# Reordering of the "sage" chunk pipeline on the tensor, scalar and vector engines, with its cross-engine waits

A Trainium2 kernel in raw Bass, reviewed for correctness before it was run.

## The reference

~~~python
import numpy as np
import jax
import jax.numpy as jnp
def _softmax(x, axis=-1):
    return jax.nn.softmax(x, axis=axis)
def _gelu(x):
    return jax.nn.gelu(x, approximate=True)
def _silu(x):
    return jax.nn.silu(x)
def _sigmoid(x):
    return jax.nn.sigmoid(x)
def _layernorm(x, axis=-1, eps=1e-05):
    m = jnp.mean(x, axis=axis, keepdims=True)
    v = jnp.var(x, axis=axis, keepdims=True)
    return (x - m) / jnp.sqrt(v + eps)
def _scatter_add(tgt, idx, src, axis=0):
    return tgt.at[idx].add(src)
def _segment_sum(src, seg, n):
    return jax.ops.segment_sum(src, seg, n)
kernel_name = 'mk_gnn_preln_d4_gnn_r32_b2fad2'
def setup_inputs(seed: int=0):
    np.random.seed(seed)
    _w = jnp.asarray
    def _rec_inputs():
        import jax
        import jax.numpy as jnp
        _gk = jax.random.key(seed)
        x = -0.000202 + 1 * jax.random.normal(jax.random.fold_in(_gk, 1), (3125, 128), jnp.float32)
        src = jax.random.randint(jax.random.fold_in(_gk, 2), (50000,), 0, 3125, jnp.int32)
        dst = jax.random.randint(jax.random.fold_in(_gk, 3), (50000,), 0, 3125, jnp.int32)
        _o = jnp.argsort(dst, stable=True)
        src = src[_o]
        dst = dst[_o]
        edge_attr_16 = 0.000254156 + 0.999948 * jax.random.normal(jax.random.fold_in(_gk, 13), (50000, 16), jnp.float32)
        edge_type_500 = jax.random.randint(jax.random.fold_in(_gk, 15), (50000,), 0, 500, jnp.int32)
        return (x, src, dst, edge_attr_16, edge_type_500)
    x, src, dst, edge_attr_16, edge_type_500 = _rec_inputs()
    def _L0_gnn_setup():
        import jax, jax.numpy as jnp
        import numpy as np
        N, E, D_IN, D_H, D_E, L = (50000, 25000, 128, 128, 16, 3)
        LN_EPS = 1e-05
        key = jax.random.key(seed)
        ks = jax.random.split(key, 8)
        x = jax.random.normal(ks[0], (N, D_IN), jnp.float32)
        edge_index = jax.random.randint(ks[1], (2, E), 0, N, jnp.int32)
        edge_attr = jax.random.normal(ks[2], (E, D_E), jnp.float32)
        s = lambda d: 1.0 / np.sqrt(d)
        lin_w = jax.random.normal(ks[3], (L, D_IN, D_H), jnp.float32) * s(D_IN)
        edge_w1 = jax.random.normal(ks[4], (L, D_E, D_H), jnp.float32) * s(D_E)
        edge_b1 = jnp.zeros((L, D_H), jnp.float32)
        edge_w2 = jax.random.normal(ks[5], (L, D_H, D_H), jnp.float32) * s(D_H)
        edge_b2 = jnp.zeros((L, D_H), jnp.float32)
        bias = jnp.zeros((L, D_H), jnp.float32)
        ln_w = jnp.ones((L, D_H), jnp.float32)
        ln_b = jnp.zeros((L, D_H), jnp.float32)
        return dict(x=x, edge_attr=edge_attr, lin_w=lin_w, edge_w1=edge_w1, edge_b1=edge_b1, edge_w2=edge_w2, edge_b2=edge_b2, bias=bias, ln_w=ln_w, ln_b=ln_b, edge_index=edge_index)
    _L0_gnn_all = _L0_gnn_setup()
    _L0_gnn_in = {k: v for k, v in _L0_gnn_all.items() if k in ('lin_w', 'edge_w1', 'edge_b1', 'edge_w2', 'edge_b2', 'bias', 'ln_w', 'ln_b')}
    del _L0_gnn_all
    def _L1_gnn_setup():
        import jax, jax.numpy as jnp
        import numpy as np
        N_NODES = 50000
        N_EDGES = 18750
        D = 128
        D_OUT = 128
        key = jax.random.key(seed)
        ks = jax.random.split(key, 6)
        features = jax.random.normal(ks[0], (N_NODES, D), dtype=jnp.float32)
        edge_index = jax.random.randint(ks[1], (2, N_EDGES), 0, N_NODES, dtype=jnp.int64)
        def xavier(k, shape):
            gain = float(np.sqrt(2.0))
            fan_out, fan_in = shape
            bound = gain * float(np.sqrt(6.0 / (fan_in + fan_out)))
            return jax.random.uniform(k, shape, jnp.float32, -bound, bound)
        W_neigh = xavier(ks[2], (D, D))
        b_neigh = jnp.zeros((D,), jnp.float32)
        W_edge = xavier(ks[3], (D, 2 * D))
        b_edge = jnp.zeros((D,), jnp.float32)
        W_lin = xavier(ks[4], (D_OUT, 2 * D))
        b_lin = jnp.zeros((D_OUT,), jnp.float32)
        return {'features': features, 'edge_index': edge_index, 'W_neigh': W_neigh, 'b_neigh': b_neigh, 'W_edge': W_edge, 'b_edge': b_edge, 'W_lin': W_lin, 'b_lin': b_lin}
    _L1_gnn_all = _L1_gnn_setup()
    _L1_gnn_in = {k: v for k, v in _L1_gnn_all.items() if k in ('W_neigh', 'b_neigh', 'W_edge', 'b_edge', 'W_lin', 'b_lin')}
    del _L1_gnn_all
    def _L2_gnn_setup():
        import jax, jax.numpy as jnp
        import numpy as np
        N_NODES = 3125
        N_EDGES = 18750
        D = 128
        EPS = 1e-05
        def _linear_params(key, d_in, d_out):
            kw, kb = jax.random.split(key)
            bound = 1.0 / np.sqrt(d_in)
            w = jax.random.uniform(kw, (d_in, d_out), minval=-bound, maxval=bound, dtype=jnp.float32)
            b = jax.random.uniform(kb, (d_out,), minval=-bound, maxval=bound, dtype=jnp.float32)
            return (w, b)
        def _layernorm(h, gamma, beta):
            mu = jnp.mean(h, axis=-1, keepdims=True)
            var = jnp.mean(jnp.square(h - mu), axis=-1, keepdims=True)
            return (h - mu) * jax.lax.rsqrt(var + EPS) * gamma + beta
        key = jax.random.key(seed)
        ks = jax.random.split(key, 6)
        x = jax.random.normal(ks[0], (N_NODES, D), dtype=jnp.float32)
        edge_index = jax.random.randint(ks[1], (2, N_EDGES), 0, N_NODES, dtype=jnp.int32)
        w_m1, b_m1 = _linear_params(ks[2], 2 * D, D)
        w_m2, b_m2 = _linear_params(ks[3], D, D)
        w_u1, b_u1 = _linear_params(ks[4], 2 * D, D)
        w_u2, b_u2 = _linear_params(ks[5], D, D)
        gamma = jnp.ones((D,), dtype=jnp.float32)
        beta = jnp.zeros((D,), dtype=jnp.float32)
        return {'x': x, 'edge_index': edge_index, 'w_m1': w_m1, 'b_m1': b_m1, 'w_m2': w_m2, 'b_m2': b_m2, 'w_u1': w_u1, 'b_u1': b_u1, 'w_u2': w_u2, 'b_u2': b_u2, 'gamma': gamma, 'beta': beta}
    _L2_gnn_all = _L2_gnn_setup()
    _L2_gnn_in = {k: v for k, v in _L2_gnn_all.items() if k in ('w_m1', 'b_m1', 'w_m2', 'b_m2', 'w_u1', 'b_u1', 'w_u2', 'b_u2', 'gamma', 'beta')}
    del _L2_gnn_all
    def _L3_gnn_setup():
        import jax, jax.numpy as jnp
        import numpy as np
        N_NODES = 50000
        N_EDGES = 18750
        N_RELS = 500
        D = 128
        key = jax.random.key(seed)
        ks = jax.random.split(key, 8)
        h = jax.random.normal(ks[0], (N_NODES, D), dtype=jnp.float32)
        norm = jax.random.uniform(ks[1], (N_NODES, 1), dtype=jnp.float32)
        rel_emb = jax.random.normal(ks[2], (N_RELS, D), dtype=jnp.float32)
        lim = np.sqrt(6.0 / (D + D)) * np.sqrt(2.0)
        W_neighbor = jax.random.uniform(ks[3], (D, D), dtype=jnp.float32, minval=-lim, maxval=lim)
        loop_weight = jax.random.uniform(ks[4], (D, D), dtype=jnp.float32, minval=-lim, maxval=lim)
        edge_src = jax.random.randint(ks[5], (N_EDGES,), 0, N_NODES, dtype=jnp.int64 if jax.config.jax_enable_x64 else jnp.int32)
        edge_dst = jax.random.randint(ks[6], (N_EDGES,), 0, N_NODES, dtype=edge_src.dtype)
        edge_type = jax.random.randint(ks[7], (N_EDGES,), 0, N_RELS, dtype=edge_src.dtype)
        return {'h': h, 'norm': norm, 'rel_emb': rel_emb, 'W_neighbor': W_neighbor, 'loop_weight': loop_weight, 'edge_src': edge_src, 'edge_dst': edge_dst, 'edge_type': edge_type}
    _L3_gnn_all = _L3_gnn_setup()
    _L3_gnn_in = {k: v for k, v in _L3_gnn_all.items() if k in ('rel_emb', 'W_neighbor', 'loop_weight')}
    del _L3_gnn_all
    return {'x': x, 'src': src, 'dst': dst, 'edge_attr_16': edge_attr_16, 'edge_type_500': edge_type_500, 'L0_gnn_lin_w': _L0_gnn_in['lin_w'], 'L0_gnn_edge_w1': _L0_gnn_in['edge_w1'], 'L0_gnn_edge_b1': _L0_gnn_in['edge_b1'], 'L0_gnn_edge_w2': _L0_gnn_in['edge_w2'], 'L0_gnn_edge_b2': _L0_gnn_in['edge_b2'], 'L0_gnn_bias': _L0_gnn_in['bias'], 'L0_gnn_ln_w': _L0_gnn_in['ln_w'], 'L0_gnn_ln_b': _L0_gnn_in['ln_b'], 'L1_gnn_W_neigh': _L1_gnn_in['W_neigh'], 'L1_gnn_b_neigh': _L1_gnn_in['b_neigh'], 'L1_gnn_W_edge': _L1_gnn_in['W_edge'], 'L1_gnn_b_edge': _L1_gnn_in['b_edge'], 'L1_gnn_W_lin': _L1_gnn_in['W_lin'], 'L1_gnn_b_lin': _L1_gnn_in['b_lin'], 'L2_gnn_w_m1': _L2_gnn_in['w_m1'], 'L2_gnn_b_m1': _L2_gnn_in['b_m1'], 'L2_gnn_w_m2': _L2_gnn_in['w_m2'], 'L2_gnn_b_m2': _L2_gnn_in['b_m2'], 'L2_gnn_w_u1': _L2_gnn_in['w_u1'], 'L2_gnn_b_u1': _L2_gnn_in['b_u1'], 'L2_gnn_w_u2': _L2_gnn_in['w_u2'], 'L2_gnn_b_u2': _L2_gnn_in['b_u2'], 'L2_gnn_gamma': _L2_gnn_in['gamma'], 'L2_gnn_beta': _L2_gnn_in['beta'], 'L3_gnn_rel_emb': _L3_gnn_in['rel_emb'], 'L3_gnn_W_neighbor': _L3_gnn_in['W_neighbor'], 'L3_gnn_loop_weight': _L3_gnn_in['loop_weight']}
def reference(x, src, dst, edge_attr_16, edge_type_500, L0_gnn_lin_w, L0_gnn_edge_w1, L0_gnn_edge_b1, L0_gnn_edge_w2, L0_gnn_edge_b2, L0_gnn_bias, L0_gnn_ln_w, L0_gnn_ln_b, L1_gnn_W_neigh, L1_gnn_b_neigh, L1_gnn_W_edge, L1_gnn_b_edge, L1_gnn_W_lin, L1_gnn_b_lin, L2_gnn_w_m1, L2_gnn_b_m1, L2_gnn_w_m2, L2_gnn_b_m2, L2_gnn_w_u1, L2_gnn_b_u1, L2_gnn_w_u2, L2_gnn_b_u2, L2_gnn_gamma, L2_gnn_beta, L3_gnn_rel_emb, L3_gnn_W_neighbor, L3_gnn_loop_weight):
    import jax
    import jax.numpy as jnp
    def _L0_gnn_ref(x, edge_attr, lin_w, edge_w1, edge_b1, edge_w2, edge_b2, bias, ln_w, ln_b, edge_index):
        import jax, jax.numpy as jnp
        import numpy as np
        N, E, D_IN, D_H, D_E, L = (50000, 25000, 128, 128, 16, 3)
        LN_EPS = 1e-05
        row, col = (edge_index[0], edge_index[1])
        n = x.shape[0]
        deg = jax.ops.segment_sum(jnp.ones(row.shape, x.dtype), col, num_segments=n)
        dis = jnp.where(deg > 0, jax.lax.rsqrt(jnp.maximum(deg, 1e-30)), 0.0)
        w = dis[row] * dis[col]
        h = x
        for l in range(L):
            hx = h @ lin_w[l]
            ea = jax.nn.relu(edge_attr @ edge_w1[l] + edge_b1[l]) @ edge_w2[l] + edge_b2[l]
            msg = hx[row] * w[:, None] + ea
            out = jax.ops.segment_sum(msg, col, num_segments=n) + bias[l]
            mu = out.mean(-1, keepdims=True)
            var = ((out - mu) ** 2).mean(-1, keepdims=True)
            h = jax.nn.relu((out - mu) * jax.lax.rsqrt(var + LN_EPS) * ln_w[l] + ln_b[l])
        return h
    def _L1_gnn_ref(features, edge_index, W_neigh, b_neigh, W_edge, b_edge, W_lin, b_lin):
        import jax, jax.numpy as jnp
        import numpy as np
        N_NODES = 50000
        N_EDGES = 18750
        D = 128
        D_OUT = 128
        n = features.shape[0]
        dst = edge_index[0]
        src = edge_index[1]
        h = features @ W_neigh.T + b_neigh
        h_src = h[src]
        edge_feats = jnp.abs(h[dst] - h_src)
        new_h = jnp.concatenate([h_src, edge_feats], axis=-1) @ W_edge.T + b_edge
        seg_sum = jax.ops.segment_sum(new_h, dst, num_segments=n)
        cnt = jax.ops.segment_sum(jnp.ones((dst.shape[0],), jnp.float32), dst, num_segments=n)[:, None]
        s = (h + seg_sum) / jnp.maximum(cnt, 1.0)
        z = jnp.concatenate([features, s], axis=-1) @ W_lin.T + b_lin
        return z
    def _L2_gnn_ref(x, edge_index, w_m1, b_m1, w_m2, b_m2, w_u1, b_u1, w_u2, b_u2, gamma, beta):
        import jax, jax.numpy as jnp
        import numpy as np
        N_NODES = 3125
        N_EDGES = 18750
        D = 128
        EPS = 1e-05
        def _linear_params(key, d_in, d_out):
            kw, kb = jax.random.split(key)
            bound = 1.0 / np.sqrt(d_in)
            w = jax.random.uniform(kw, (d_in, d_out), minval=-bound, maxval=bound, dtype=jnp.float32)
            b = jax.random.uniform(kb, (d_out,), minval=-bound, maxval=bound, dtype=jnp.float32)
            return (w, b)
        def _layernorm(h, gamma, beta):
            mu = jnp.mean(h, axis=-1, keepdims=True)
            var = jnp.mean(jnp.square(h - mu), axis=-1, keepdims=True)
            return (h - mu) * jax.lax.rsqrt(var + EPS) * gamma + beta
        row, col = (edge_index[0], edge_index[1])
        m_in = jnp.concatenate([x[row], x[col]], axis=-1)
        m = jax.nn.relu(m_in @ w_m1 + b_m1) @ w_m2 + b_m2
        agg = jax.ops.segment_sum(m, col, num_segments=x.shape[0])
        u_in = jnp.concatenate([x, agg], axis=-1)
        h = jax.nn.relu(u_in @ w_u1 + b_u1) @ w_u2 + b_u2
        return _layernorm(h, gamma, beta) + x
    def _L3_gnn_ref(h, norm, rel_emb, W_neighbor, loop_weight, edge_src, edge_dst, edge_type):
        import jax, jax.numpy as jnp
        import numpy as np
        N_NODES = 50000
        N_EDGES = 18750
        N_RELS = 500
        D = 128
        loop_message = h @ loop_weight
        relation = rel_emb[edge_type]
        node = h[edge_src]
        msg = (node + relation) @ W_neighbor
        agg = jax.ops.segment_sum(msg, edge_dst, num_segments=h.shape[0])
        node_repr = agg * norm
        node_repr = jax.nn.relu(node_repr + loop_message)
        return node_repr
    edge_index = jnp.stack([src, dst])
    deg = jnp.maximum(jax.ops.segment_sum(jnp.ones(dst.shape, jnp.float32), dst, num_segments=3125), 1.0)
    deg_isqrt = deg ** (-0.5)
    h = jnp.maximum(_layernorm(x, axis=-1), 0.0)
    x = x + _L0_gnn_ref(h, edge_attr_16, L0_gnn_lin_w, L0_gnn_edge_w1, L0_gnn_edge_b1, L0_gnn_edge_w2, L0_gnn_edge_b2, L0_gnn_bias, L0_gnn_ln_w, L0_gnn_ln_b, edge_index)
    h = jnp.maximum(_layernorm(x, axis=-1), 0.0)
    x = x + _L1_gnn_ref(h, edge_index, L1_gnn_W_neigh, L1_gnn_b_neigh, L1_gnn_W_edge, L1_gnn_b_edge, L1_gnn_W_lin, L1_gnn_b_lin)
    h = jnp.maximum(_layernorm(x, axis=-1), 0.0)
    x = x + _L2_gnn_ref(h, edge_index, L2_gnn_w_m1, L2_gnn_b_m1, L2_gnn_w_m2, L2_gnn_b_m2, L2_gnn_w_u1, L2_gnn_b_u1, L2_gnn_w_u2, L2_gnn_b_u2, L2_gnn_gamma, L2_gnn_beta)
    h = jnp.maximum(_layernorm(x, axis=-1), 0.0)
    x = x + _L3_gnn_ref(h, deg_isqrt[:, None], L3_gnn_rel_emb, L3_gnn_W_neighbor, L3_gnn_loop_weight, src, dst, edge_type_500)
    return x
_drawn_inputs = setup_inputs
def setup_inputs(seed=0):
    import zlib
    import numpy as np
    out = dict(_drawn_inputs(seed))
    spreads = {'L0_gnn_edge_b1': (0.0, 0.1),
     'L0_gnn_edge_b2': (0.0, 0.1),
     'L0_gnn_bias': (0.0, 0.8),
     'L0_gnn_ln_w': (1.0, 0.2),
     'L0_gnn_ln_b': (0.0, 0.1),
     'L1_gnn_b_neigh': (0.0, 0.1),
     'L1_gnn_b_edge': (0.0, 0.1),
     'L1_gnn_b_lin': (0.0, 0.1),
     'L2_gnn_gamma': (1.0, 0.2),
     'L2_gnn_beta': (0.0, 0.1)}
    factors = {'L2_gnn_b_u1': 5.495}
    for name, (base, spread) in spreads.items():
        noise = np.random.default_rng([zlib.crc32(name.encode()), seed]).standard_normal(out[name].shape)
        drawn = base * np.exp(spread * noise) if base else spread * noise
        out[name] = jnp.asarray(drawn.astype(out[name].dtype))
    for name, factor in factors.items():
        out[name] = (out[name] * factor).astype(out[name].dtype)
    return out
~~~

## The kernel before

This version passed the check below.

Parts that the change does not touch are left out, as marked.

~~~python
from contextlib import ExitStack
import numpy as np
import concourse.bass as bass
from concourse import mybir
F32 = mybir.dt.float32
I32 = mybir.dt.int32
BF16 = mybir.dt.bfloat16
ALU = mybir.AluOpType
ACT = mybir.ActivationFunctionType
AX = mybir.AxisListType
D = 128
N = 3125
E = 50000
DE = 16
NRELS = 500
LAYERS = 3
EPS = 1e-5
NB = -(-N // 128)
NP = NB * 128
CB = 5
CH = NB // CB
CW = CB * 128
U = 8
H = U // 2
ITERS = -(-E // (128 * U))
TILES = ITERS * U
HALVES = 2 * ITERS
WIN = 128
TB = 4
TR = NRELS // TB
MS = 2 * D + 1
NACC = 4
DUMP = NP
WEIGHTS = ["lin0", "lin1", "lin2", "ew0", "ew1", "ew2", "neigh", "edge_a", "edge_b", "l1_a", "l1_b",
           "m1_a", "m1_b", "m2", "u1_a", "u1_b", "u2", "neighbor", "loop"]
ROWS = ["lnw0", "lnw1", "lnw2", "lnb0", "lnb1", "lnb2", "bias0", "bias1", "bias2", "eb0", "eb1", "eb2",
# ... lines 37 to 54 left out
def build(nc, x_in, src_in, dst_in, typ_in, srcrow_in, dstrow_in, dstgrp_in, ea_in, w_in, w1_in, rows_in, cols_in, rel_in, relblk_in, out):
    ctx = ExitStack()
    with ctx:
        def sb(name, shape, dt=F32):
            return ctx.enter_context(nc.sbuf_tensor(name, shape, dt))
        def sem(name):
            return ctx.enter_context(nc.semaphore(name))
        def dram(name, shape, dt=F32):
            return nc.dram_tensor(name, shape, dt, kind="Internal").ap()
# ... lines 64 to 138 left out
        ps = ctx.enter_context(nc.psum_tensor("ps", [128, 4096], F32))
# ... lines 140 to 176 left out
        W = {n: wts[:, k, :] for k, n in enumerate(WEIGHTS)}
# ... lines 178 to 194 left out
        BANKS = [(k, min(512, NP - k)) for k in range(0, NP, 512)]
        def ln_dve(t):
            return [t + "." + k for k in ("st", "mv", "ve", "r0", "r1", "r2", "r3", "co")]
        def ln_act(t):
            return [t + ".sd", t + ".out"]
        def both(n_lag, m_lag):
            return [(lag, [step]) for pair in zip(ln_dve("n"), ln_dve("m")) for lag, step in zip((n_lag, m_lag), pair)]
        GCN_STEPS = {
            "pe": [(0, ["ta", "mb"]), (2, ["tr", "mm"])],
            "act": [(0, ["sa", "sb"]), (2, ["hT"]), (1, ln_act("n")), (2, ["tab"])],
            "dve": [(1, ["z0", "z1", "z2"]), (2, ["b", "hd"]), (1, ln_dve("n"))],
            "pool": [(2, ["w"]), (0, ["c1", "c2"]), (1, ["cl"])],
        }
        STEPS = {
            "start": {
                "pe": [(1, ["tr", "mm"])],
                "act": [(0, ["xc"] + ln_act("m")), (1, ["hT", "tab"])],
                "dve": [(0, ln_dve("m"))],
            },
            "scale": {"dve": [(0, ["hd"])]},
            "gcn0": GCN_STEPS, "gcn1": GCN_STEPS,
            "gcn2": {
                "pe": [(0, ["ta", "mb"]), (3, ["tr", "mm", "mz"])],
                "act": [(0, ["sa", "sb"]), (3, ["hT"]), (2, ["xw"]), (1, ["n.sd"]), (2, ["m.sd"]), (1, ["n.out"]),
                        (2, ["m.out"]), (3, ["kp"])],
                "dve": [(1, ["z0", "z1", "z2"]), (2, ["b", "xn"])] + both(1, 2) + [(3, ["hn", "zs"])],
                "pool": [(2, ["w"]), (0, ["c1", "c2"]), (1, ["cl"])],
            },
            "sage": {
                "pe": [(1, ["me", "tr", "mz"]), (2, ["tr2", "mp", "mq", "mu"]), (0, ["ta", "tb"])],
                "act": [(1, ["hT"]), (2, ["hT2"]), (1, ["xw", "m.sd"]), (2, ["tp", "us"]), (0, ["sa", "sb"]),
                        (1, ["m.out", "kp"])],
                "dve": [(1, ["c1", "c3"]), (0, ["s2", "cn", "rc"]), (1, ["z0", "xn"] + ln_dve("m")[:3]), (2, ["tq"]),
                        (1, ln_dve("m")[3:])],
                "pool": [(1, ["c0", "c2"]), (0, ["s0", "s1"])],
            },
            "mlp": {
                "pe": [(1, ["my"]), (0, ["ag", "mu"]), (3, ["tr", "ml"])],
                "act": [(0, ["sa"]), (3, ["hT"]), (2, ["xw"]), (1, ["n.sd"]), (2, ["m.sd"]), (0, ["ur"]),
                        (3, ["zs"]), (1, ["n.out"]), (2, ["m.out"])],
                "dve": [(1, ["y"]), (2, ["b", "hb", "xn"])] + both(1, 2)[:2] + [(0, ["ua"])] + both(1, 2)[2:],
                "pool": [(2, ["w"]), (1, ["cl"])],
            },
            "rel": {"pe": [(0, ["mn"])], "act": [(0, ["sa"])], "dve": [(0, ["c0", "c1", "c2"])]},
        }
        PHASES = list(STEPS)
        LAST_LAG = {ph: max(lag for stages in STEPS[ph].values() for lag, _ in stages) for ph in PHASES}
        STEP0 = 32
        done_in = {e: [] for e in ("pe", "act", "dve", "pool")}
        def names_of(e, ph):
            return [n for _, names in STEPS[ph].get(e, []) for n in names]
        def start_of(e, ph):
            return STEP0 + sum((CH + LAST_LAG[p]) * len(names_of(e, p)) for p in PHASES[:PHASES.index(ph)])
        def at(e, ph, c, name, back=0):
            names = names_of(e, ph)
            lag = [lag for lag, stage in STEPS[ph][e] if name in stage][0]
            return c * len(names) + (start_of(e, ph) + names.index(name) + 1 + (lag - back) * len(names))
        def end(e, ph):
            return start_of(e, ph) + (CH + LAST_LAG[ph]) * len(names_of(e, ph))
        step_sem = {"pe": pe_n, "act": act_n, "dve": dve_n, "pool": pool_n}
        def tick(e, ph, name, ins):
            assert name == names_of(e, ph)[len(done_in[e])], (e, ph, name)
            done_in[e].append(name)
            ins.then_inc(step_sem[e], 1)
        def over_chunks(eng, e, ph, *stages):
            names = names_of(e, ph)
            def body(k):
# ... lines 262 to 277 left out
        STORES = {"start": 0, "scale": 1, "gcn0": 1, "gcn1": 1, "gcn2": 1, "sage": 2, "mlp": 1, "rel": 1}
# ... lines 279 to 283 left out
        GRP_CHAIN = 10
        DEG_CHAIN = 25
        DEG_READY = DEG_CHAIN
        PASSES = ["gcn0", "gcn1", "gcn2", "sage", "mlp", "rel"]
        GCN = PASSES[0:3]
        BEFORE = dict(gcn0="scale", gcn1="gcn0", gcn2="gcn1", mlp="gcn2", rel="mlp")
        USED_IN = {
# ... lines 291 to 326 left out
        SHARE = ITERS // CH
# ... lines 328 to 477 left out
        def _(pool):
# ... lines 479 to 542 left out
            for layer in range(LAYERS):
# ... lines 544 to 550 left out
                def bias_terms(c):
# ... lines 552 to 554 left out
                    tick("pool", ph, "c1", pool.tensor_tensor(bt, row(f"eb{layer}"), per_node(deg, c), ALU.mult))
                    pool.wait_ge(pool_n, at("pool", ph, c, "c1"))
                    pool.sem_inc(passed, 1)
                    tick("pool", ph, "c2", pool.tensor_tensor(bt, bt, row(f"bias{layer}"), ALU.add))
# ... lines 559 to 607 left out
            def half_sum(c):
                pool.wait_ge(dve_n, at("dve", "sage", c, "s2", back=1))
                for k in range(2):
                    pool.wait_ge(sm_in[k], c * 32 + 32)
# ... lines 612 to 614 left out
            def bias_counted(c):
                pool.wait_ge(dve_n, at("dve", "sage", c, "s2"))
                pool.wait_ge(dve_n, at("dve", "sage", c, "c3", back=1))
                pool.sem_inc(passed, 1)
                tick("pool", "sage", "c0", pool.tensor_tensor(
# ... lines 620 to 633 left out
        def _(dve):
# ... lines 635 to 672 left out
            def after(ph, c, name):
                dve.wait_ge(dve_n, at("dve", ph, c, name))
            def ln_steps(ph, t, src, written):
                v, sd, y, part, inv, shift = (lns[t][:, k, :] for k in range(6))
                def make_stats(c):
# ... lines 678 to 691 left out
                def invert(c):
                    dve.wait_ge(act_n, at("act", ph, c, t + ".sd"))
                    return dve.reciprocal(y, sd)
                def newton1(c):
# ... lines 696 to 708 left out
                return [lambda c, n=n, make=make: step(ph, n, make(c)) for n, make in zip(ln_dve(t), makers, strict=True)]
            def ln(ph, c, t, src, written=None):
                for run in ln_steps(ph, t, src, written):
                    run(c)
# ... lines 713 to 844 left out
            for layer in range(LAYERS):
# ... lines 846 to 852 left out
                def unite(c):
                    z = acc_rows(0, c)
                    dve.wait_ge(pe_n, at("pe", ph, c, "ta"))
                    dve.wait_ge(act_n, at("act", ph, c, "sa"))
                    step(ph, "z0", dve.tensor_tensor(z, psv(ps_t), per_node(dis, c), ALU.mult))
                    after(ph, c, "z0")
                    dve.wait_ge(pe_n, at("pe", ph, c, "mb"))
                    step(ph, "z1", dve.tensor_tensor(z, z, psv(ps_m), ALU.add))
# ... lines 861 to 864 left out
                def scaled(c):
                    add_bias(ph, c, f"lnb{layer}")
                    dve.wait_ge(pe_n, at("pe", ph, c, "tr", back=1))
                    step(ph, "hd", dve.scalar_tensor_tensor(out=o[:, :, :], in0=hh[:, :, :], scalar=0.0,
                                                            in1=per_node(dis, c), op0=ALU.max, op1=ALU.mult))
                def onto_x(c):
                    add_bias(ph, c, f"lnb{layer}")
                    dve.wait_ge(act_n, at("act", ph, c, "m.out", back=1))
                    step(ph, "xn", dve.scalar_tensor_tensor(out=ta[:, :, :], in0=hh[:, :, :], scalar=0.0,
                                                            in1=x[:, blk(c), :], op0=ALU.max, op1=ALU.add))
                def layer1_parts(c):
                    dve.wait_ge(pe_n, at("pe", ph, c, "mm"))
                    dve.wait_ge(stored, stored_at(ph, c, back=1))
                    dve.wait_ge(act_n, at("act", ph, c, "kp", back=1))
                    step(ph, "hn", dve.tensor_tensor(tb[:, :, :], psv(ps_o), row("b_neigh"), ALU.add))
                    dve.wait_ge(pe_n, at("pe", ph, c, "mz"))
                    step(ph, "zs", dve.tensor_tensor(side[:, blk(c), :], psv(ps_h), row("b_lin"), ALU.add))
                if layer < LAYERS - 1:
                    rows_of_z = ta
                    over_chunks(dve, "dve", ph, unite, scaled, lambda c: ln(ph, c, "n", ta, "z2"))
                else:
                    rows_of_z = z_rows
                    over_chunks(dve, "dve", ph, unite, onto_x,
                                *in_turn(ln_steps(ph, "n", z_rows, "z2"), ln_steps(ph, "m", ta, "xn")), layer1_parts)
            def edge_half(i, hf, prior, windows, last):
                r, tile = slice(hf * H, hf * H + H), i * U + hf * H
# ... lines 891 to 939 left out
            ph = "sage"
            def near_and_far(c):
                dve.wait_ge(pe_n, at("pe", "sage", c, "me"))
                dve.wait_ge(pool_n, at("pool", "sage", c, "c2"))
                step("sage", "c1", dve.tensor_tensor(m_ab, m_ab, psv(ps_o), ALU.add))
                after("sage", c, "c1")
                dve.wait_ge(pe_n, at("pe", "sage", c, "tr", back=1))
                step("sage", "c3", dve.tensor_tensor(o[:, :, :], m_ab,
                                                     rcnt[:, 1, :].unsqueeze(2).to_broadcast([128, CB, D]), ALU.mult))
            def sum_up(c):
                dve.wait_ge(pool_n, at("pool", "sage", c, "s1"))
                dve.wait_ge(pe_n, at("pe", "sage", c, "tb", back=1))
                dve.wait_ge(pool_n, at("pool", "sage", c, "c0", back=1))
                step("sage", "s2", dve.tensor_tensor(summ, pair[:, 0, :, :], pair[:, 1, :, :], ALU.add))
                after("sage", c, "s2")
                step("sage", "cn", dve.tensor_scalar(rcnt[:, 0, :], summ[:, :, 2 * D], 1.0, None, ALU.max))
                after("sage", c, "cn")
                step("sage", "rc", dve.reciprocal(rcnt[:, 1, :], rcnt[:, 0, :]))
            def layer2_parts(c):
                dve.wait_ge(pe_n, at("pe", "sage", c, "mq"))
                dve.wait_ge(stored, stored_at("sage", c, 1, back=1))
                step("sage", "tq", dve.tensor_tensor(m_bb, psv(ps_m), row("b_m1"), ALU.add))
            def sage_out(c):
                dve.wait_ge(pe_n, at("pe", "sage", c, "mz"))
                step("sage", "z0", dve.tensor_tensor(m_cb, side[:, blk(c), :], psv(ps_t), ALU.add))
                after("sage", c, "z0")
                dve.wait_ge(act_n, at("act", "sage", c, "m.out", back=1))
                step("sage", "xn", dve.tensor_tensor(ta[:, :, :], m_cb, x[:, blk(c), :], ALU.add))
                for run in norm_steps[:3]:
                    run(c)
            def norm_end(c):
                for run in norm_steps[3:]:
                    run(c)
            norm_steps = ln_steps("sage", "m", ta, "xn")
            over_chunks(dve, "dve", ph, near_and_far, sum_up, sage_out, layer2_parts, norm_end)
            loads.n += ITERS
            gb0 = ITERS + 1
            with dve.If(unfitting == 0):
                window_pass("mlp", 1, ahead=one_hot_T_half, this=mix_half)
            with dve.Else():
                one_hot_pass((diff[:, 0, 0, :], gb0))
            ph = "mlp"
            def mlp_onto_x(c):
                add_bias("mlp", c, "beta")
                step("mlp", "hb", dve.tensor_tensor(m_cb, hh[:, :, :], keep[:, blk(c), :], ALU.add))
                after("mlp", c, "hb")
                dve.wait_ge(act_n, at("act", "mlp", c, "m.out", back=1))
                step("mlp", "xn", dve.tensor_tensor(tb[:, :, :], m_cb, x[:, blk(c), :], ALU.add))
            def mlp_rows(c):
                dve.wait_ge(pe_n, at("pe", "mlp", c, "my"))
                dve.wait_ge(act_n, at("act", "mlp", c, "n.out", back=1))
                step("mlp", "y", dve.tensor_tensor(o[:, :, :], row("b_u2"), psv(ps_o), ALU.add))
            def mlp_hidden(c):
                dve.wait_ge(pe_n, at("pe", "mlp", c, "mu"))
                dve.wait_ge(act_n, at("act", "mlp", c, "ur", back=1))
                step("mlp", "ua", dve.tensor_tensor(m_a, side_fm[:, nodes(c)], ps_m, ALU.add))
            norms = in_turn(ln_steps(ph, "n", o, "y"), ln_steps(ph, "m", tb, "xn"))
            over_chunks(dve, "dve", ph, mlp_rows, mlp_onto_x, *norms[:2], mlp_hidden, *norms[2:])
            with dve.If(unfitting == 0):
                window_pass("rel", 1, ahead=types_half, with_hot=narrow_half)
            with dve.Else():
                one_hot_pass((zf[:, :], gb0 + TILES))
            ph = "rel"
            def outputs(c):
                dve.wait_ge(pe_n, at("pe", ph, c, "mn"))
                step(ph, "c0", dve.tensor_tensor(o[:, :, :], psv(ps_o), per_node(norm, c), ALU.mult))
                after(ph, c, "c0")
                step(ph, "c1", dve.tensor_tensor(ta[:, :, :], o[:, :, :], side[:, blk(c), :], ALU.add))
                after(ph, c, "c1")
                dve.wait_ge(stored, stored_at(ph, c, back=1))
                step(ph, "c2", dve.scalar_tensor_tensor(out=tb[:, :, :], in0=ta[:, :, :], scalar=0.0,
                                                        in1=x[:, blk(c), :], op0=ALU.max, op1=ALU.add))
            over_chunks(dve, "dve", ph, outputs)
        @block.scalar
        def _(act):
# ... lines 1015 to 1023 left out
            def root(ph, c, t):
                act.wait_ge(dve_n, at("dve", ph, c, t + ".ve"))
                step(ph, t + ".sd", act.activation(lns[t][:, 1, :], lns[t][:, 0, :], ACT.Sqrt))
            def normed(ph, c, t, src, func, again=None, dst=hh):
                act.wait_ge(dve_n, at("dve", ph, c, t + ".co"))
# ... lines 1029 to 1033 left out
                step(ph, t + ".out", last)
            def ln(ph, c, t, src, func, again=None):
                root(ph, c, t)
                normed(ph, c, t, src, func, again)
            def turned(ph, c, name, pe_name, free):
                act.wait_ge(pe_n, at("pe", ph, c, pe_name))
                act.wait_ge(pe_n, free)
                copy(ph, name, hT[:, :], ps_h)
            def new_x(ph, c, rows):
                act.wait_ge(dve_n, at("dve", ph, c, "xn"))
                copy(ph, "xw", x[:, blk(c), :], rows[:, :, :])
            def keep_rows(ph, c, rows):
                copy(ph, "kp", keep[:, blk(c), :], rows[:, :, :])
            def table_out(ph, c):
                act.wait_ge(pe_n, at("pe", ph, c, "mm"))
                act.wait_ge(stored, stored_at(ph, c, back=1))
                copy(ph, "tab", tb[:, :, :].rearrange("p b f -> p (b f)"), ps_o)
            def start_norm(c):
                act.wait_ge(act_n, at("act", "start", c, "m.out", back=1))
                copy("start", "xc", ta[:, :, :], x[:, blk(c), :])
                ln("start", c, "m", ta, ACT.Relu, lambda c: act.wait_ge(pe_n, at("pe", "start", c, "tr", back=1)))
            def first_table(c):
                turned("start", c, "hT", "tr", at("pe", "start", c, "mm", back=1))
                act.wait_ge(pe_n, at("pe", "start", c, "mm"))
                copy("start", "tab", side_fm[:, nodes(c)], ps_o)
            act.wait_ge(in_x, 16)
            over_chunks(act, "act", "start", start_norm, first_table)
            act.wait_ge(dve_c, DEG_CHAIN + 1)
            act.activation(small[:, 1, :], small[:, 0, :], ACT.Sqrt).then_inc(act_c, 1)
# ... lines 1063 to 1087 left out
            for layer in range(LAYERS):
# ... lines 1089 to 1105 left out
                def h_kept(c):
                    act.wait_ge(dve_n, at("dve", ph, c, "hn"))
                    keep_rows(ph, c, tb)
                def sums_of(c):
                    act.wait_ge(full, 1 + fulls.n)
                    act.wait_ge(pe_n, at("pe", ph, c, "ta", back=1))
                    copy(ph, "sa", s_a[:, :], acc[:, 0, nodes(c)])
                    act.wait_ge(pe_n, at("pe", ph, c, "mb", back=1))
                    copy(ph, "sb", s_b[:, :], acc[:, 1, nodes(c)])
                if layer < LAYERS - 1:
                    over_chunks(act, "act", ph, sums_of,
                                lambda c: turned(ph, c, "hT", "tr", at("pe", ph, c, "mm", back=1)),
                                lambda c: ln(ph, c, "n", ta, ACT.Identity,
                                             lambda c: act.wait_ge(dve_n, at("dve", ph, c, "hd", back=1))),
                                lambda c: table_out(ph, c))
                else:
                    over_chunks(act, "act", ph, sums_of,
                                lambda c: turned(ph, c, "hT", "tr", at("pe", ph, c, "mz", back=1)),
                                lambda c: new_x(ph, c, ta), lambda c: root(ph, c, "n"), lambda c: root(ph, c, "m"),
                                lambda c: normed(ph, c, "n", z_rows, ACT.Identity,
                                                 lambda c: act.wait_ge(dve_n, at("dve", ph, c, "xn", back=1))),
                                lambda c: normed(ph, c, "m", ta, ACT.Relu,
                                                 lambda c: act.wait_ge(pe_n, at("pe", ph, c, "tr", back=1)), dst=o),
                                h_kept)
            def edge_half(i, hf, prior, windows):
# ... lines 1131 to 1142 left out
                    act.wait_ge(added[j], i * 32 + 16 * (hf - 1))
                at_ps = 0 if windows else 2048 * hf
                act.activation(sums[:, r, :], ps[:, at_ps:at_ps + 2048].rearrange("p (j f) -> p j f", j=H)[:, :, 0:MS],
                               ACT.Copy).then_inc(summed, 1)
            def sage_pass(windows):
                edge_half(0, 0, False, windows)
                edge_half(0, 1, False, windows)
                with act.Fori(1, ITERS) as i:
                    edge_half(i, 0, True, windows)
                    edge_half(i, 1, True, windows)
            with act.If(unfitting == 0):
                sage_pass(True)
            with act.Else():
                sage_pass(False)
            ph = "sage"
            def sage_parts(c):
                act.wait_ge(pe_n, at("pe", "sage", c, "mp"))
                act.wait_ge(stored, stored_at("sage", c, 0, back=1))
                copy("sage", "tp", tb[:, :, :].rearrange("p b f -> p (b f)"), ps_o)
                act.wait_ge(pe_n, at("pe", "sage", c, "mu"))
                step("sage", "us", act.activation(side_fm[:, nodes(c)], ps_t, ACT.Identity, bias=bu1_col[:, 0:1]))
            def sage_sums(c):
                act.wait_ge(pe_n, at("pe", "sage", c, "ta"))
                act.wait_ge(pe_n, at("pe", "sage", c, "me", back=1))
                copy("sage", "sa", s_a[:, :], ps_t)
                act.wait_ge(pe_n, at("pe", "sage", c, "tb"))
                copy("sage", "sb", s_b[:, :], ps_m)
            def sage_root(c):
                new_x("sage", c, ta)
                root("sage", c, "m")
            def sage_normed(c):
                act.wait_ge(act_n, at("act", "sage", c, "kp", back=1))
                normed("sage", c, "m", ta, ACT.Relu, lambda c: act.wait_ge(pe_n, at("pe", "sage", c, "tr2", back=1)))
                act.wait_ge(act_n, at("act", "sage", c, "m.out"))
                keep_rows("sage", c, hh)
            over_chunks(act, "act", ph,
                        lambda c: turned("sage", c, "hT", "tr", at("pe", "sage", c, "mu", back=2)),
                        lambda c: turned("sage", c, "hT2", "tr2", at("pe", "sage", c, "mz", back=-1)),
                        sage_root, sage_parts, sage_sums, sage_normed)
            with act.If(unfitting == 0):
                relu_halves("mlp")
                sums_are_in("mlp", 1)
            with act.Else():
                acc_cleared("mlp")
                with act.Fori(0, TILES) as t:
                    relus.enter(t, 1)
                    mixes.enter(t, 1)
                    act.wait_ge(msg_s, mixes.next())
                    act.wait_ge(seg, t + (1 + TILES * 2 * LAYERS))
                    act.activation(zf[:, :], diff[:, 0, 0, :], ACT.Relu).then_inc(relu, 1)
                    relus.next()
                relus.leave(TILES)
                mixes.leave(TILES)
                sums_out(0)
            ph = "mlp"
            def mlp_agg(c):
                act.wait_ge(pe_n, at("pe", "mlp", c, "ag"))
                act.wait_ge(pe_n, at("pe", "mlp", c, "mu", back=1))
                copy("mlp", "sa", s_a[:, :], ps_t)
            def mlp_relu(c):
                act.wait_ge(dve_n, at("dve", "mlp", c, "ua"))
                act.wait_ge(pe_n, at("pe", "mlp", c, "my", back=1))
                step("mlp", "ur", act.activation(s_b[:, :], m_a, ACT.Relu))
            def mlp_side(c):
                act.wait_ge(pe_n, at("pe", "mlp", c, "ml"))
                act.wait_ge(dve_n, at("dve", "mlp", c, "ua"))
                step("mlp", "zs", act.activation(side_fm[:, nodes(c)], ps_m, ACT.Copy))
            def m_b_free(c):
                act.wait_ge(stored, stored_at("mlp", c, back=1))
                act.wait_ge(pe_n, at("pe", "mlp", c, "tr", back=1))
            over_chunks(act, "act", ph, mlp_agg,
                        lambda c: turned("mlp", c, "hT", "tr", at("pe", "mlp", c, "ml", back=1)),
                        lambda c: new_x("mlp", c, tb), lambda c: root("mlp", c, "n"),
                        lambda c: root("mlp", c, "m"), mlp_relu, mlp_side,
                        lambda c: normed("mlp", c, "n", o, ACT.Identity,
                                         lambda c: act.wait_ge(dve_n, at("dve", "mlp", c, "hb", back=1))),
                        lambda c: normed("mlp", c, "m", tb, ACT.Relu, m_b_free, dst=m_bb))
            def counts_out(i, last):
                for hf in range(2):
# ... lines 1222 to 1232 left out
            def rel_sums(c):
                act.wait_ge(full, 1 + fulls.n)
                act.wait_ge(pe_n, at("pe", "rel", c, "mn", back=1))
                copy("rel", "sa", s_a[:, :], acc[:, 0, nodes(c)])
            over_chunks(act, "act", ph, rel_sums)
        @block.tensor
        def _(pe):
# ... lines 1240 to 1291 left out
            def next_table(ph, c, mm_weight):
                pe.wait_ge(dve_n, at("dve", ph, c, "hd"))
                pe.wait_ge(act_n, at("act", ph, c, "hT", back=1))
                turn(ph, c, "tr", ps_h, o_blk)
                pe.wait_ge(act_n, at("act", ph, c, "hT"))
                pe.wait_ge(act_n, at("act", ph, c, "tab", back=1))
                by_rows(ph, "mm", ps_o, [(hT, mm_weight)])
            def first_table(c):
                pe.wait_ge(act_n, at("act", "start", c, "m.out"))
                pe.wait_ge(act_n, at("act", "start", c, "hT", back=1))
                turn("start", c, "tr", ps_h, hh_blk)
                pe.wait_ge(act_n, at("act", "start", c, "hT"))
                pe.wait_ge(act_n, at("act", "start", c, "tab", back=1))
                by_rows("start", "mm", ps_o, [(hT, "lin0")])
# ... lines 1306 to 1378 left out
            for layer in range(LAYERS):
# ... lines 1380 to 1404 left out
                def gcn_sums(c):
                    pe.wait_ge(act_n, at("act", ph, c, "sa"))
                    pe.wait_ge(dve_n, at("dve", ph, c, "z0", back=1))
                    turn(ph, c, "ta", ps_t, lambda k: s_a[:, k * 128:k * 128 + 128])
                    pe.wait_ge(act_n, at("act", ph, c, "sb"))
                    pe.wait_ge(dve_n, at("dve", ph, c, "z1", back=1))
                    by_rows(ph, "mb", ps_m, [(s_b, f"ew{layer}")])
                def layer1_tables(c):
                    pe.wait_ge(act_n, at("act", ph, c, "m.out"))
                    pe.wait_ge(dve_n, at("dve", ph, c, "zs", back=1))
                    turn(ph, c, "tr", ps_h, o_blk)
                    pe.wait_ge(act_n, at("act", ph, c, "hT"))
                    pe.wait_ge(dve_n, at("dve", ph, c, "hn", back=1))
                    by_rows(ph, "mm", ps_o, [(hT, "neigh")])
                    by_rows(ph, "mz", ps_h, [(hT, "l1_a")])
                if layer < LAYERS - 1:
                    over_chunks(pe, "pe", ph, gcn_sums, lambda c: next_table(ph, c, f"lin{layer + 1}"))
                else:
                    over_chunks(pe, "pe", ph, gcn_sums, layer1_tables)
            pe.wait_ge(act_n, end("act", "gcn2"))
            pe.wait_ge(dve_n, end("dve", "gcn2"))
# ... lines 1426 to 1429 left out
                elif prior:
                    pe.wait_ge(summed, i * 2 + hf)
                pe.wait_ge(eq_s, i * 2 + hf + 3)
                pe.wait_ge(abs_s, i * 2 + hf + 2)
                pe.sem_inc(passed, 1)
                for j in range(H):
                    k = (0 if windows else 2048 * hf) + 512 * j
                    last = pe.matmul(ps[:, k:k + MS], eq[:, hf, j, :], msg[:, hf * H + j, :], start=True, stop=True)
                last.then_inc(mrg, 1)
            with pe.If(unfitting == 0):
                window_pass("sage", own_half, lambda p, i, hf: edge_half(i, hf, True, True))
            with pe.Else():
                edge_half(0, 0, False)
                edge_half(0, 1, False)
                with pe.Fori(1, ITERS) as i:
                    edge_half(i, 0, True)
                    edge_half(i, 1, True)
            ph = "sage"
            pe.wait_ge(summed, ITERS * 2 + 1)
            def far_sums(c):
                pe.wait_ge(act_n, at("act", "sage", c, "sb"))
                pe.wait_ge(act_n, at("act", "sage", c, "tp", back=2))
                by_rows("sage", "me", ps_o, [(s_a, "edge_a"), (s_b, "edge_b")])
                pe.wait_ge(dve_n, at("dve", "sage", c, "c3"))
                pe.wait_ge(act_n, at("act", "sage", c, "hT2", back=2))
                turn("sage", c, "tr", ps_h, o_blk)
                pe.wait_ge(act_n, at("act", "sage", c, "hT"))
                by_rows("sage", "mz", ps_t, [(hT, "l1_b")])
            def layer2_tables(c):
                pe.wait_ge(act_n, at("act", "sage", c, "m.out"))
                pe.wait_ge(act_n, at("act", "sage", c, "hT", back=-1))
                turn("sage", c, "tr2", ps_h, hh_blk)
                pe.wait_ge(act_n, at("act", "sage", c, "hT2"))
                pe.wait_ge(dve_n, at("dve", "sage", c, "c1", back=-1))
                by_rows("sage", "mp", ps_o, [(hT, "m1_a")])
                by_rows("sage", "mq", ps_m, [(hT, "m1_b")])
                pe.wait_ge(dve_n, at("dve", "sage", c, "z0", back=-1))
                for lo, hi in ((0, 512), (512, CW)):
                    last = pe.matmul(ps_t[:, lo:hi], W["u1_a"], hT[:, lo:hi], start=True, stop=True)
                tick("pe", "sage", "mu", last)
            def sums_turned(c):
                pe.wait_ge(dve_n, at("dve", "sage", c, "s2"))
                pe.wait_ge(act_n, at("act", "sage", c, "us", back=2))
                turn("sage", c, "ta", ps_t, lambda k: summ[:, k, 0:D])
                pe.wait_ge(dve_n, at("dve", "sage", c, "tq", back=2))
                turn("sage", c, "tb", ps_m, lambda k: summ[:, k, D:2 * D])
            over_chunks(pe, "pe", ph, far_sums, layer2_tables, sums_turned)
            pe.wait_ge(act_n, end("act", "sage"))
            pe.wait_ge(dve_n, end("dve", "sage"))
            def through_relu(t):
                relus.enter(t, 1)
                pe.wait_ge(relu, relus.next())
            with pe.If(unfitting == 0):
                window_pass("mlp", own_half, seg_half)
            with pe.Else():
                sum_pass(zf[:, :], through_relu)
                relus.leave(TILES)
            full_n += 1
            pe.wait_ge(full, full_n)
            pe.wait_ge(deg_back, 16)
            ph = "mlp"
            eb = rows[0:1, ROWS.index("b_m2"), :]
            def mlp_out(c):
                pe.wait_ge(act_n, at("act", "mlp", c, "ur"))
                pe.wait_ge(dve_n, at("dve", "mlp", c, "y", back=1))
                by_rows("mlp", "my", ps_o, [(s_b, "u2")])
            def mlp_in(c):
                pe.wait_ge(act_n, at("act", "mlp", c, "sa", back=1))
                for lo, hi in ((0, 512), (512, CW)):
                    pe.matmul(ps_t[:, lo:hi], W["m2"], acc[:, 0, bass.ds(c * CW + lo, hi - lo)], start=True, stop=False)
                    last = pe.matmul(ps_t[:, lo:hi], eb, deg_row[0:1, bass.ds(c * CW + lo, hi - lo)], start=False, stop=True)
                tick("pe", "mlp", "ag", last)
                pe.wait_ge(act_n, at("act", "mlp", c, "sa"))
                pe.wait_ge(act_n, at("act", "mlp", c, "zs", back=4))
                pe.wait_ge(dve_n, at("dve", "mlp", c, "ua", back=1))
                for lo, hi in ((0, 512), (512, CW)):
                    last = pe.matmul(ps_m[:, lo:hi], W["u1_b"], s_a[:, lo:hi], start=True, stop=True)
                tick("pe", "mlp", "mu", last)
            def mlp_loop(c):
                pe.wait_ge(act_n, at("act", "mlp", c, "m.out"))
                pe.wait_ge(act_n, at("act", "mlp", c, "hT", back=1))
                turn("mlp", c, "tr", ps_h, m_b_blk)
                pe.wait_ge(act_n, at("act", "mlp", c, "hT"))
                pe.wait_ge(dve_n, at("dve", "mlp", c, "ua", back=-3))
                by_rows("mlp", "ml", ps_m, [(hT, "loop")])
            over_chunks(pe, "pe", ph, mlp_out, mlp_in, mlp_loop)
            pe.wait_ge(act_n, end("act", "mlp"))
            pe.wait_ge(dve_n, end("dve", "mlp"))
# ... lines 1518 to 1529 left out
            def neighbors(c):
                pe.wait_ge(act_n, at("act", ph, c, "sa"))
                pe.wait_ge(dve_n, at("dve", ph, c, "c0", back=1))
                by_rows(ph, "mn", ps_o, [(s_a, "neighbor")])
            over_chunks(pe, "pe", ph, neighbors)
def kernel(**inputs):
    import concourse.bacc as bacc
# ... lines 1537 to 1574 left out
    args = {k: nc.dram_tensor(k, v.shape, mybir.dt.from_np(v.dtype), kind="ExternalInput").ap() for k, v in arrays.items()}
    out = nc.dram_tensor("out", (NP, D), F32, kind="ExternalOutput").ap()
# ... lines 1577 to 1580 left out
~~~

## The change

The change reorders the software pipeline of the "sage" node pass. Within a trip, the turning of the next chunk's summed messages (`ta`, `tb`) and their copies (`sa`, `sb`) now come before the layer-2 tables of the chunk two behind. The layer norm becomes one run on the vector engine and one on the scalar engine instead of two split parts. The waits protecting the shared PSUM areas `ps_t` and `ps_m` are moved to suit the new order.

~~~diff
--- before.py
+++ after.py
@@ -220,13 +220,12 @@
                 "dve": [(1, ["z0", "z1", "z2"]), (2, ["b", "xn"])] + both(1, 2) + [(3, ["hn", "zs"])],
                 "pool": [(2, ["w"]), (0, ["c1", "c2"]), (1, ["cl"])],
             },
             "sage": {
-                "pe": [(1, ["me", "tr", "mz"]), (2, ["tr2", "mp", "mq", "mu"]), (0, ["ta", "tb"])],
-                "act": [(1, ["hT"]), (2, ["hT2"]), (1, ["xw", "m.sd"]), (2, ["tp", "us"]), (0, ["sa", "sb"]),
-                        (1, ["m.out", "kp"])],
-                "dve": [(1, ["c1", "c3"]), (0, ["s2", "cn", "rc"]), (1, ["z0", "xn"] + ln_dve("m")[:3]), (2, ["tq"]),
-                        (1, ln_dve("m")[3:])],
+                "pe": [(1, ["me", "tr", "mz"]), (0, ["ta", "tb"]), (2, ["tr2", "mp", "mq", "mu"])],
+                "act": [(1, ["hT"]), (0, ["sa", "sb"]), (2, ["hT2"]), (1, ["xw"] + ln_act("m") + ["kp"]),
+                        (2, ["tp", "us"])],
+                "dve": [(1, ["c1", "c3"]), (0, ["s2", "cn", "rc"]), (1, ["z0", "xn"] + ln_dve("m")), (2, ["tq"])],
                 "pool": [(1, ["c0", "c2"]), (0, ["s0", "s1"])],
             },
             "mlp": {
                 "pe": [(1, ["my"]), (0, ["ag", "mu"]), (3, ["tr", "ml"])],
@@ -964,15 +963,10 @@
                 step("sage", "z0", dve.tensor_tensor(m_cb, side[:, blk(c), :], psv(ps_t), ALU.add))
                 after("sage", c, "z0")
                 dve.wait_ge(act_n, at("act", "sage", c, "m.out", back=1))
                 step("sage", "xn", dve.tensor_tensor(ta[:, :, :], m_cb, x[:, blk(c), :], ALU.add))
-                for run in norm_steps[:3]:
-                    run(c)
-            def norm_end(c):
-                for run in norm_steps[3:]:
-                    run(c)
-            norm_steps = ln_steps("sage", "m", ta, "xn")
-            over_chunks(dve, "dve", ph, near_and_far, sum_up, sage_out, layer2_parts, norm_end)
+                ln("sage", c, "m", ta, "xn")
+            over_chunks(dve, "dve", ph, near_and_far, sum_up, sage_out, layer2_parts)
             loads.n += ITERS
             gb0 = ITERS + 1
             with dve.If(unfitting == 0):
                 window_pass("mlp", 1, ahead=one_hot_T_half, this=mix_half)
@@ -1166,20 +1160,19 @@
                 act.wait_ge(pe_n, at("pe", "sage", c, "me", back=1))
                 copy("sage", "sa", s_a[:, :], ps_t)
                 act.wait_ge(pe_n, at("pe", "sage", c, "tb"))
                 copy("sage", "sb", s_b[:, :], ps_m)
-            def sage_root(c):
+            def sage_normed(c):
                 new_x("sage", c, ta)
                 root("sage", c, "m")
-            def sage_normed(c):
                 act.wait_ge(act_n, at("act", "sage", c, "kp", back=1))
                 normed("sage", c, "m", ta, ACT.Relu, lambda c: act.wait_ge(pe_n, at("pe", "sage", c, "tr2", back=1)))
                 act.wait_ge(act_n, at("act", "sage", c, "m.out"))
                 keep_rows("sage", c, hh)
             over_chunks(act, "act", ph,
-                        lambda c: turned("sage", c, "hT", "tr", at("pe", "sage", c, "mu", back=2)),
+                        lambda c: turned("sage", c, "hT", "tr", at("pe", "sage", c, "mu", back=2)), sage_sums,
                         lambda c: turned("sage", c, "hT2", "tr2", at("pe", "sage", c, "mz", back=-1)),
-                        sage_root, sage_parts, sage_sums, sage_normed)
+                        sage_normed, sage_parts)
             with act.If(unfitting == 0):
                 relu_halves("mlp")
                 sums_are_in("mlp", 1)
             with act.Else():
@@ -1453,28 +1446,30 @@
                 pe.wait_ge(dve_n, at("dve", "sage", c, "c3"))
                 pe.wait_ge(act_n, at("act", "sage", c, "hT2", back=2))
                 turn("sage", c, "tr", ps_h, o_blk)
                 pe.wait_ge(act_n, at("act", "sage", c, "hT"))
+                pe.wait_ge(act_n, at("act", "sage", c, "us", back=2))
                 by_rows("sage", "mz", ps_t, [(hT, "l1_b")])
             def layer2_tables(c):
                 pe.wait_ge(act_n, at("act", "sage", c, "m.out"))
                 pe.wait_ge(act_n, at("act", "sage", c, "hT", back=-1))
                 turn("sage", c, "tr2", ps_h, hh_blk)
                 pe.wait_ge(act_n, at("act", "sage", c, "hT2"))
                 pe.wait_ge(dve_n, at("dve", "sage", c, "c1", back=-1))
                 by_rows("sage", "mp", ps_o, [(hT, "m1_a")])
+                pe.wait_ge(act_n, at("act", "sage", c, "sb", back=-2))
                 by_rows("sage", "mq", ps_m, [(hT, "m1_b")])
-                pe.wait_ge(dve_n, at("dve", "sage", c, "z0", back=-1))
                 for lo, hi in ((0, 512), (512, CW)):
                     last = pe.matmul(ps_t[:, lo:hi], W["u1_a"], hT[:, lo:hi], start=True, stop=True)
                 tick("pe", "sage", "mu", last)
             def sums_turned(c):
                 pe.wait_ge(dve_n, at("dve", "sage", c, "s2"))
-                pe.wait_ge(act_n, at("act", "sage", c, "us", back=2))
+                pe.wait_ge(act_n, at("act", "sage", c, "us", back=3))
+                pe.wait_ge(dve_n, at("dve", "sage", c, "z0", back=1))
                 turn("sage", c, "ta", ps_t, lambda k: summ[:, k, 0:D])
-                pe.wait_ge(dve_n, at("dve", "sage", c, "tq", back=2))
+                pe.wait_ge(dve_n, at("dve", "sage", c, "tq", back=3))
                 turn("sage", c, "tb", ps_m, lambda k: summ[:, k, D:2 * D])
-            over_chunks(pe, "pe", ph, far_sums, layer2_tables, sums_turned)
+            over_chunks(pe, "pe", ph, far_sums, sums_turned, layer2_tables)
             pe.wait_ge(act_n, end("act", "sage"))
             pe.wait_ge(dve_n, end("dve", "sage"))
             def through_relu(t):
                 relus.enter(t, 1)
~~~

## The check

The check is the build for the chip, then a run in the instruction-level simulator with its race detector on. The run must end, and the outputs must be finite and agree with the reference within bounds. The ways it can end:

A. it passes
B. a data race: two accesses to the same memory (SBUF, PSUM or DRAM) that nothing orders, a PSUM bank conflict among them
C. a semaphore race: a wait that different increments can meet, or an increment or clear that is not ordered with a wait and can change what the wait sees
D. deadlock or hang: instructions wait on each other for ever, whether the build finds the cycle, the simulator stops, or the run times out
E. NaN or inf turns up in an output or on the way
F. wrong values: finite, but they differ from the reference by more than the check allows
G. a read of memory that was never written or still holds another tile's data, or an access out of bounds
H. the build refuses the kernel: no space, an operand or instruction that the hardware rules do not allow, or a check of the builder such as low-precision accumulation
I. the chip stops the program with an error

## The review, before the run

**Notation.** `CH` = 5 and the largest lag is 2, so each engine makes trips T = 0..6. By its formula, `at(e, ph, c, name, back)` names the step on trip c + lag − back. The new order on trip T is:
- PE: me, tr, mz (T−1); ta, tb (T); tr2, mp, mq, mu (T−2).
- ACT: hT (T−1); sa, sb (T); hT2 (T−2); xw, m.sd, m.out, kp (T−1); tp, us (T−2).
- DVE: c1, c3 (T−1); s2, cn, rc (T); z0, xn and the norm (T−1); tq (T−2).

The body of `over_chunks` is not shown. A stage whose chunk lies outside 0..4 cannot run, because `half_sum` would wait for loads that never come and `nodes(c)` would leave its tensor. Such a stage must therefore advance its counter without executing its waits.

**`ps_t`, the riskiest area.** It has three writers (mz, ta, mu) and three readers (z0 on DVE; sa and us on ACT).
- mz(T−1) after us(T−3): the new `"us", back=2` names trip T−1. Safe.
- ta(T) after z0(T−1): the new `"z0", back=1` names trip T. Safe.
- mu(T−2) after sa(T): the new `"sb", back=-2` before mq names trip T, and sa precedes sb. Safe.
- mu(T−2) after z0(T−1): the removed `pe.wait_ge(dve_n, at("dve", "sage", c, "z0", back=-1))` used to order this pair. Now only the z0 wait inside `sums_turned` does, because PE passes it before mu.

That last cover exists only when `sums_turned` runs, on T = 0..4. On T = 5 its chunk would be 5, so it is skipped. On that trip far_sums still runs chunk 4, so mz(4) writes `ps_t` and z0(4) reads it. layer2_tables runs chunk 3, so mu(3) overwrites `ps_t`.

The waits before mu(3) are:
- m.out(3), on trip 4.
- hT on trip 5.
- hT2(3), on trip 5.
- c1 on trip 5.
- The skipped sb position on trip 5.

On DVE, c1(4) comes before z0(4), so it proves nothing about z0. On ACT, hT2(3) comes before xw(4), the first ACT step that depends on z0(4) through xn. hT2 also waits for mz(4), but that is z0's producer, not z0 itself. No chain runs from z0(4) to mu(3). PE writes the bank while DVE may be reading it. The Trainium skill's PSUM page says a TensorE write and a VectorE access to the same bank and quadrant at once is a collision the hardware does not arbitrate. This place deserves the least trust.

**Trip 6.** mu(4) after us(3) is covered: hT2(4) follows us(3) in ACT's order, and mz and z0 are idle.

**`ps_m`.**
- tb(T) waits for tq on trip T−1 (`back=3`).
- mq(T−2) waits for sb(T).
- On trips 5 and 6, where tb is skipped, the c1 wait before mp names a DVE step later than the previous trip's tq. Safe.

**`ps_o`.** me waits for tp on trip T−1, and mp waits for c1 on trip T. On trip 6, hT2 lies after the previous tp. Safe.

**`ps_h` and `hT`.** tr waits for hT2 on trip T−1, and tr2 for hT on trip T. hT is freed by mu on trip T−1, and hT2 by mz on trip T. Safe.

**SBUF.**
- `s_a`/`s_b`: sa waits for me(T−1), and me waits for sb. Safe.
- `summ`: s2 waits for the previous tb and for Pool's c0. Safe.
- `hh`: m.out waits for tr2 on trip T and for the previous kp. Safe.
- `ta` rows: xn waits for the previous m.out. Safe.

**Deadlock.** A trip runs me, c1, c3, tr, hT, mz, z0, ta, tb, sa, sb, tr2, hT2, mp, mq, mu, with tp, us and tq at the end. Every other wait points to an earlier trip or an earlier step. s2 and Pool's steps depend on the previous trip and on Pool's own earlier steps. No cycle.

**Counts.** ACT keeps 10 names, PE 9 and DVE 16. The stage order matches each name list, so the assertion in `tick` holds. `back=3` at c = 0 names a value at or below the phase start, which is already reached.

**Numerics and shapes.** Operands and arithmetic are unchanged.

Chances: A 7%, B 86%, C 2%, D 2%, E 0.5%, F 1%, G 0.5%, H 0.5%, I 0.5%.

Forecast: B

## The result

The version failed with a data race.

~~~text
PsumBankConflict: PSUM bank conflict (core 0): PE WRITE(ps) and the earlier DVE READ(ps) both use PSUM bank 0, partitions 0-31, and nothing orders them: the earlier instruction is DVE instruction #2290 and engine PE is only synchronized with DVE instructions through #2289. Two engines may not access one 2048-byte PSUM bank within the same 32-partition quadrant at the same time, reads included and whether or not their bytes overlap (here partitions 0-127 on DVE and 0-127 on PE): the bank is one single-ported RAM per partition and the hardware does not arbitrate. On trn2 the NEFF runs to completion and NRT reports TRAINIUM_NC_ERROR_TYPE_PSUM_COLLISION (NRT_EXEC_COMPLETED_WITH_ERR, code 1004), a colliding read can return corrupted data and a colliding Activation or DVE write is mostly dropped; measured for every pairing of a PE write, an Activation read or write and a DVE read or write in one block, clean across quadrants and across banks. Order the two with a semaphore wait, or put them on different banks. (neuron-cc's scheduler fences such pairs, in a pass concourse does not run; Tile serializes the accesses to each PSUM bank.)
Prior Instruction I-5177 : DVE TensorTensor wait:S[pe_n]>=188 out=[dt.float32@msg_set+1280:[[2056, 128], [1, 640]]] in=[dt.float32@side_set+2560:[[3200, 128], [1, 640]], dt.float32@ps_set:[[4096, 128], [1, 640]]] op=AluOpType.add  update:S[dve_n]++1
Current Instruction I-9176 :  PE Matmult out=[dt.float32@ps_set:[[4096, 128], [1, 512]]] in=[dt.float32@hT_set:[[640, 128], [1, 512]], dt.float32@wts_set+1792:[[2432, 128], [1, 128]]] start_tensor_calc=True stop_tensor_calc=True tile_size=(128, 128) tile_position=(0, 0) 
~~~

## The repair

A later version passed the same check. Against the failing version:

~~~diff
--- before.py
+++ after.py
@@ -1451,19 +1451,21 @@
                 by_rows("sage", "mz", ps_t, [(hT, "l1_b")])
             def layer2_tables(c):
                 pe.wait_ge(act_n, at("act", "sage", c, "m.out"))
                 pe.wait_ge(act_n, at("act", "sage", c, "hT", back=-1))
                 turn("sage", c, "tr2", ps_h, hh_blk)
                 pe.wait_ge(act_n, at("act", "sage", c, "hT2"))
                 pe.wait_ge(dve_n, at("dve", "sage", c, "c1", back=-1))
                 by_rows("sage", "mp", ps_o, [(hT, "m1_a")])
                 pe.wait_ge(act_n, at("act", "sage", c, "sb", back=-2))
+                pe.wait_ge(dve_n, at("dve", "sage", c, "tq", back=1))
                 by_rows("sage", "mq", ps_m, [(hT, "m1_b")])
+                pe.wait_ge(dve_n, at("dve", "sage", c, "z0", back=-1))
                 for lo, hi in ((0, 512), (512, CW)):
                     last = pe.matmul(ps_t[:, lo:hi], W["u1_a"], hT[:, lo:hi], start=True, stop=True)
                 tick("pe", "sage", "mu", last)
             def sums_turned(c):
                 pe.wait_ge(dve_n, at("dve", "sage", c, "s2"))
                 pe.wait_ge(act_n, at("act", "sage", c, "us", back=3))
                 pe.wait_ge(dve_n, at("dve", "sage", c, "z0", back=1))
                 turn("sage", c, "ta", ps_t, lambda k: summ[:, k, 0:D])
                 pe.wait_ge(dve_n, at("dve", "sage", c, "tq", back=3))
~~~

## Why

The fault is on `ps_t`, in the drain of the "sage" pipeline, between the vector engine's `z0` and the tensor engine's `mu`.

**The two instructions.**
- The DVE instruction reads `side_set+2560`. A chunk is `CB * D` = 640 columns, so this is chunk 4.
- Its wait is `S[pe_n]>=188`. The PE steps before "sage" give a start of 32 + 12 + 28 + 28 + 40 = 140. `mz` is third of nine names with lag 1, so chunk 4's value is 4·9 + 140 + 3 + 9 = 188. The reader is therefore `z0` of chunk 4, on trip 5 counting from 0.
- The PE matmul uses `wts_set+1792`, and 1792 / 128 = 14, which is `u1_a`. It is the first matmul of `mu`, writing columns 0 to 511 of `ps_t`, in bank 0.

**Which `mu`.** `mu` has lag 2, so trip 5 runs chunk 3 and trip 6 runs chunk 4. Before `mu` of chunk 4, PE waits for `hT2` of chunk 4. That step follows ACT's `m.out` of chunk 4, which depends on `z0` of chunk 4 through `xn`. The pair the tool names must therefore be `mu` of chunk 3, on trip 5.

**Why nothing orders them.** The edit deleted `pe.wait_ge(dve_n, at("dve", "sage", c, "z0", back=-1))` from `layer2_tables`. It put `pe.wait_ge(dve_n, at("dve", "sage", c, "z0", back=1))` into `sums_turned`, now run earlier in the same trip.

On trips 2 to 4 that wait still precedes `mu`. `sums_turned` has lag 0, though, so on trip 5 its chunk would be 5, while `CH` is 5 and the last chunk is 4. The stage does no work there, and its wait goes with it. `far_sums` still runs chunk 4 on trip 5, so `mz` writes `ps_t` and `z0` reads it. `layer2_tables` runs chunk 3 and overwrites it.

The latest DVE step PE waits for on that trip is `c3` of chunk 4, in `far_sums`, and `z0` is the next computing step on DVE. This fits "only synchronized with DVE instructions through #2289", with the read at #2290. The body of `over_chunks` is left out, but the message agrees with the wait being absent on that trip.

PE's waits on ACT do not help. `hT2` of chunk 3 comes before `xw` of chunk 4, the first ACT step of the trip that depends on `z0`.

**The repair.** The line that removes the fault is the restored `z0` wait with `back=-1`, placed after `mq` and before `mu`. For chunk 3 it names lag 1 + 1 on top of 3, which is trip 5, `z0` of chunk 4. It sits in the stage that does the overwriting, so it is present whenever `mu` is. It is a true cure, because `z0` increments `dve_n` on its own instruction. It adds no cycle: `z0` of chunk 4 needs `mz` of chunk 4, which PE issues earlier in the same trip.

The other added line, `pe.wait_ge(dve_n, at("dve", "sage", c, "tq", back=1))`, cannot cure this pair. For chunk 3 it names `tq` on trip 4, which DVE runs before `z0` on trip 5. It guards `mq` against the previous trip's `tq`, which reads `ps_m`.

**Not settled.** The two lines were only run together. Whether the `tq` wait was needed depends on how the left-out `over_chunks` counts idle steps. The `z0` wait alone is not run.

## On a chip

It could do harm on a chip. The Trainium skill's PSUM page says that a TensorE write and a VectorE read in one bank and quadrant at the same time end the run with error status 1004 and mostly give the reader wrong data. By the code, `mu` also overwrites the very columns `z0` is reading; whether the two would meet in time on a chip is not run.

## The review in hindsight

The review forecast B and named the pair and trip that the tool's message works out to: `z0` of chunk 4 against `mu` of chunk 3 on trip 5. The deciding step was "That last cover exists only when `sums_turned` runs, on T = 0..4." It then went through the waits left in `layer2_tables` before `mu` and argued that none implies `z0`. It did not list the `c3` wait in `far_sums`, which names a later DVE step than `c1` but still one before `z0`.

One line rests on less than the rest. For `ps_m` on trips 5 and 6 it wrote that "the c1 wait before mp names a DVE step later than the previous trip's tq. Safe." On trip 6 that `c1` is an idle step, and how idle steps are counted is in the lines left out. The repair added a direct `tq` wait there; no run shows whether it was needed.

## What to carry to other kernels

When a wait moves from one stage of a software pipeline to another, compare the trips on which each stage runs. A stage with a smaller lag goes idle first in the drain, and where an idle stage skips its waits they stop protecting the stages that still work. Put the wait in the stage that overwrites the buffer, and walk the fill and drain trips separately from the steady ones. For PSUM, look at each engine that reads or writes the bank, since a wait on one reader need not cover another.
